# A change to a kernel

A Trainium2 kernel in raw Bass. Each change is traced through the code before it is run; then its result is given, and at the end why.

## The inputs

From the reference program:

~~~python
kernel_name = 'mk_gnn_ffn_d1_gnn_r32_d356f4'
~~~

The reference program's inputs, by name, type and shape:

~~~text
x: float32 [10000, 512]
src: int32 [10000]
dst: int32 [10000]
L0_gnn_W_self: float32 [3, 512, 512]
L0_gnn_W_neigh: float32 [3, 512, 512]
L0_gnn_b: float32 [3, 512]
L0_ffn_Wg: float32 [512, 8]
L0_ffn_W1: float32 [8, 512, 64]
L0_ffn_b1: float32 [8, 64]
L0_ffn_W2: float32 [8, 64, 512]
L0_ffn_b2: float32 [8, 512]
L0_ffn_ln_g: float32 [512]
L0_ffn_ln_b: float32 [512]
L0_ffn_out_g: float32 [512]
L0_ffn_out_b: float32 [512]
~~~

## The kernel

This version passes the check below. Parts that the changes do not touch are left out, as marked.

~~~python
from contextlib import ExitStack
import concourse.bass as bass
from concourse import mybir
ALU = mybir.AluOpType
ACT = mybir.ActivationFunctionType
AX = mybir.AxisListType
F32 = mybir.dt.float32
F16 = mybir.dt.float16
BF16 = mybir.dt.bfloat16
I32 = mybir.dt.int32
U32 = mybir.dt.uint32
P = 128
N = 10000
E = 10000
D = 512
KC = D // P
LAYERS = 3
# ... lines 18 to 20 left out
T = -(-E // EPT)
# ... lines 22 to 48 left out
GROUP = 4
# ... lines 50 to 53 left out
class Tile:
# ... lines 55 to 64 left out
    def slot(self, ring):
        return self.t % ring
    @property
    def group(self):
        return self.t // GROUP
    @property
    def place(self):
        return self.t % GROUP
    @property
    def ends_group(self):
        return self.place == GROUP - 1 or self.t == T - 1
    def landed(self, ring):
        before = self.run * ((T + ring - 1 - self.t % ring) // ring)
# ... lines 78 to 83 left out
def run_tiles(tiles, stages, run=0):
    offs = [o for o, _ in stages]
    run_steps(tiles, stages, -max(max(offs), 0), tiles - min(min(offs), 0), run)
# ... lines 87 to 95 left out
def after(eng, sem, n):
    if n > 0:
        eng.wait_ge(sem, n)
# ... lines 99 to 137 left out
        self.tr = sem("turned")
        self.ht = sem("ht")
        self.y = sem("y")
        self.yhi = sem("yhi")
        self.ylo = sem("ylo")
        self.sp = sem("own")
        self.sev = sem("self")
class FfnSems:
    def __init__(self, sem):
        self.out = [sem(f"f3_out{i}") for i in range(2)]
        self.x2 = sem("f3_x2")
        self.bnx = sem("f3_bnx")
        self.aggx = sem("f3_aggx")
        self.ssf = sem("f3_ssf")
        self.lnv = sem("f3_lnv")
        self.pw = sem("f3_pw")
        self.nb = sem("f3_nb")
        self.rest = sem("f3_rest")
        self.xn = sem("f3_xn")
        self.xhi = sem("f3_xhi")
        self.xlo = sem("f3_xlo")
        self.ht = [sem(f"f3_ht{i}") for i in range(HT_RING)]
        self.gate = sem("f3_gate")
        self.logit = sem("f3_logit")
        self.top = sem("f3_top")
        self.topi = sem("f3_topi")
        self.gap = sem("f3_gap")
        self.hot = sem("f3_hot")
        self.th = sem("f3_th")
        self.w48 = sem("f3_w48")
        self.pad = sem("f3_pad")
        self.wt = sem("f3_wt")
        self.wtt = sem("f3_wtt")
        self.up = sem("f3_up")
        self.gel = sem("f3_gel")
        self.spread = sem("f3_spread")
        self.hs = sem("f3_hs")
# ... lines 175 to 182 stand in the diff
        self.prior = [sem(f"f3_prior{i}") for i in range(2)]
        self.o = sem("f3_o")
def build(nc, x, src, dst, W_self, W_neigh, b, Wg, W1, b1, W2, b2, ln_g, ln_b, out_g, out_b, out):
    with ExitStack() as ctx:
        def sb(name, shape, dt=F32):
            return ctx.enter_context(nc.sbuf_tensor(name, shape, dt))
        def ps(name, shape, dt=F32):
            return ctx.enter_context(nc.psum_tensor(name, shape, dt))
        def sem(name):
            return ctx.enter_context(nc.semaphore(name))
        def dram(name, shape, dt):
            return nc.dram_tensor(name, shape, dt)
        Yd = [dram(f"y_rows{l}", [N, 2 * D], F16) for l in range(LAYERS)]
        Sd0 = dram("self_rows0", [N, D], F32)
        Sd = [None] + [dram(f"self_rows{l}", [SLOTS, D], F32) for l in (1, 2)]
        info = dram("node_info", [N, 2], F32)
        table = dram("slot_table", [SLOTS, 2], F32)
        NAMES = ["n0", "s0", "n1", "s1", "n2", "s2", "w1", "w2"]
        WT = {n: sb(f"w_{n}", [P, 2, KC, D], F16) for n in NAMES}
        wg16 = sb("wg16", [P, KC, 2 * EXPERTS], F16)
        b2s = sb("b2s", [P, D], F16)
        spread = sb("spread", [P, D], F16)
        iden_up = sb("iden_up", [P, P], F16)
        raw = sb("raw", [P, 2, KC, D])
        sq = sb("sq", [P, KC, D])
        ups = sb("ups", [P, 16])
        downs = sb("downs", [P, 16])
        nrm = sb("nrm", [P, 16])
        cmax = sb("cmax", [P, 16])
        bias = sb("bias", [P, LAYERS, D])
        b1b = sb("b1b", [P, D])
        ogb = sb("ogb", [P, D])
        obb = sb("obb", [P, D])
        wgr = sb("wgr", [P, KC, EXPERTS])
        wgs = sb("wgs", [P, KC, EXPERTS])
        bgb = sb("bgb", [P, EXPERTS])
        b2r = sb("b2r", [6 * EXPERTS, D])
# ... lines 220 to 227 left out
        bmat = sb("bmat", [P, KC, P])
# ... lines 229 to 264 left out
        SB = [sb(f"SB{i}", [P, D]) for i in range(2)]
# ... lines 266 to 341 left out
        ctx.enter_context(nc.allow_non_contiguous_dma(reason="the layernorm's gain and bias, as columns"))
# ... lines 343 to 345 left out
        f3 = FfnSems(sem)
        XR = [area[:, 16 * D + D * i:16 * D + D * (i + 1)] for i in range(X_RING)]
        def ring(at, n):
            return [area[:, at + D * i:at + D * (i + 1)] for i in range(n)]
        X2 = ring(0, X2_RING)
        XN = ring(16 * D, 2)
        GEL = ring(18 * D, 2)
        Z = ring(20 * D, 2)
        rawf = raw.rearrange("p a c n -> p (a c n)")
        OUT = [rawf[:, D * i:D * (i + 1)] for i in range(2)]
        FH = [rawf[:, D * (2 + i):D * (3 + i)].bitcast(F16).rearrange("p (a n) -> p a n", a=2) for i in range(2)]
        HS = [rawf[:, D * (4 + i):D * (5 + i)] for i in range(2)]
        HTR = []
        for name in ("n0", "s0"):
            flat = WT[name].rearrange("p a c n -> p (a c n)")
            HTR += [flat[:, 2 * D * i:2 * D * (i + 1)].rearrange("p (a c n) -> p a c n", a=2, c=KC) for i in range(4)]
        late = WT["n1"].rearrange("p a c n -> p (a c n)").bitcast(F32)
        late_at = [0]
        def lt(n, dt=F32, parts=P):
            at = late_at[0]
            late_at[0] = at + n
            v = late[0:parts, at:at + n]
            return v if dt is F32 else v.bitcast(dt)
        mvb = lt(4 * GROUP).rearrange("p (i t two) -> p i t two", i=2, two=2)
        vvb = lt(4 * GROUP).rearrange("p (i t two) -> p i t two", i=2, two=2)
        pwb = lt(4 * GROUP).rearrange("p (i t two) -> p i t two", i=2, two=2)
        nbb = lt(2 * GROUP).rearrange("p (i t) -> p i t", i=2)
        r2b = lt(4 * GROUP).rearrange("p (i t) -> p i t", i=4)
        ezb = lt(4 * GROUP).rearrange("p (i t) -> p i t", i=4)
        lgb = lt(2 * GROUP * EXPERTS).rearrange("p (i t e) -> p i t e", i=2, t=GROUP)
        gvb = lt(2 * GROUP * 8).rearrange("p (i t e) -> p i t e", i=2, t=GROUP)
        gib = lt(2 * GROUP * 8, U32).rearrange("p (i t e) -> p i t e", i=2, t=GROUP)
        gapb = lt(2 * GROUP).rearrange("p (i t) -> p i t", i=2)
        thb = lt(2 * GROUP).rearrange("p (i t) -> p i t", i=2)
        hotb = lt(4 * GROUP * EXPERTS).rearrange("p (i t k e) -> p i t k e", i=2, t=GROUP, k=2)
        prb = lt(2 * GROUP).rearrange("p (t k) -> p t k", k=2)
        phb = lt(GROUP, F16).rearrange("p (t k) -> p t k", k=2)
        plb = lt(2 * GROUP).rearrange("p (t k) -> p t k", k=2)
        W128 = lt(GROUP * P, F16).rearrange("p (i t n) -> p i t n", i=2, t=GROUP)
# ... lines 385 to 392 stand in the diff
        psW = psY[1]
        psO = psS
        def products(eng, acc, lhs, w, stop=True):
            n = 0
            for c in range(KC):
                for a, bpart in ((0, 0), (0, 1), (1, 0)):
                    mm = eng.matmul(acc, lhs[:, a, c, :], w[:, bpart, c, :], start=(n == 0),
                                    stop=(stop and n == 3 * KC - 1))
                    n += 1
            return mm
        @block.sync
        def _(sp):
            def load_weight(m):
                name = NAMES[m]
                if m >= 2:
                    sp.wait_ge(s_wlo, m - 1)
                    sp.wait_ge(s_whi, m - 1)
                to = raw[:, m % 2, :, :]
                if name == "w1":
                    for c in range(KC):
                        sp.dma_start(to[:, c, :].rearrange("p (e h) -> p e h", e=EXPERTS),
                                     W1[:, c * P:(c + 1) * P, :].rearrange("e p h -> p e h")).then_inc(s_wload[m % 2], 16)
                elif name == "w2":
                    w2f = W2.rearrange("e h d -> (e h) d")
                    for c in range(KC):
                        sp.dma_start(to[:, c, :], w2f[c * P:(c + 1) * P, :]).then_inc(s_wload[m % 2], 16)
                else:
                    w, l = M_OF[name]
                    for c in range(KC):
                        sp.dma_start(to[:, c, :], w[l, c * P:(c + 1) * P, :]).then_inc(s_wload[m % 2], 16)
            def small_loads():
                sp.dma_start(bcol[:, :], ln_b.rearrange("(c p) -> p c", p=P)).then_inc(s_bload, 16)
                sp.dma_start(gcol[:, :], ln_g.rearrange("(c p) -> p c", p=P)).then_inc(s_bload, 16)
                for l in range(LAYERS):
                    sp.dma_start(bias[:, l, :], b[l, :].partition_broadcast(P)).then_inc(s_bload, 16)
                sp.dma_start(b1b[:, :], b1.rearrange("e h -> (e h)").partition_broadcast(P)).then_inc(s_bload, 16)
                sp.dma_start(ogb[:, :], out_g.partition_broadcast(P)).then_inc(s_bload, 16)
                sp.dma_start(obb[:, :], out_b.partition_broadcast(P)).then_inc(s_bload, 16)
# ... lines 431 to 451 left out
            def store(t):
# ... lines 453 to 457 left out
                sp.dma_start(Sd0[bass.ds(t.t * P, rows), :], SB[t.slot(2)][0:rows, :]).then_inc(s.s2[t.slot(2)], 16)
# ... lines 459 to 461 left out
            for l in (1, 2):
# ... lines 463 to 470 left out
                def store_self(t, s=s, l=l):
                    sp.wait_ge(s.sev, (t + 1).n)
                    sp.dma_start(Sd[l][bass.ds(t.t * P, P), :], SB[t.slot(2)][:, :]).then_inc(s.s2[t.slot(2)], 16)
                if l == 1:
                    run_tiles(T, [(0, store_self)])
                else:
# ... lines 477 to 480 left out
                    run_tiles(T, [(0, store_self), (5, load_self), (2, out_bias)], 1)
# ... lines 482 to 487 left out
            def turn_x(t):
                t = t.own
                i, q = t.slot(2), t.slot(HT_RING)
                sp.wait_ge(f3.xhi, (t + 1).n)
                sp.wait_ge(f3.xlo, (t + 1).n)
                after(sp, f3.down, (t + (1 - HT_RING)).n)
# ... lines 494 to 496 left out
            run_tiles(T, [(6, load_self3), (-1, turn_x)], 2)
        @block.gpsimd
        def _(pool):
# ... lines 500 to 573 left out
            for l in (1, 2, 3):
# ... lines 575 to 581 left out
                def gather(t, s=s, l=l):
# ... lines 583 to 587 left out
                def by_node(t, s=s, l=l):
# ... lines 589 to 594 left out
                    to, frm = (Sl[i], Sd0) if l == 1 else (X[i], x)
                    pool.indirect_dma_start(to[:, :], None, frm[:, :],
                                            bass.IndirectOffsetOnAxis(ap=pinT[:, t.t:t.t + 1], axis=0),
                                            bounds_check=node_limit, oob_is_err=False
                                            ).then_inc((s.x if l == 1 else s.xg)[i], 16)
                def norm(t, s=s, l=l):
                    i = t.slot(2)
                    pool.wait_ge(s.ss, (t + 1).n)
                    after(pool, s.hlo, (t + -1).n)
                    pool.tensor_tensor(scl[:, i:i + 1], ssm[:, i:i + 1], halfpow[:, 1:2], ALU.pow).then_inc(s.sc, 1)
                def put_y(t, s=s, l=l):
                    i = t.slot(2)
                    pool.wait_ge(s.yhi, (t + 1).n)
                    pool.wait_ge(s.ylo, (t + 1).n)
                    pool.indirect_dma_start(Yd[l][:, :], bass.IndirectOffsetOnAxis(ap=poutT[:, t.t:t.t + 1], axis=0),
                                            YB[i][:, :], None, bounds_check=node_limit, oob_is_err=False
                                            ).then_inc(s.ys[i], 16)
                if l < 3:
                    st = [(6, gather), (0, put_y), (3, norm)]
                    if l == 1:
                        st.append((5, by_node))
                    run_tiles(T, st, l - 1)
            s = ph[3]
            def pow_of_group(t):
                t = t.own
                if not t.ends_group:
                    return
                g, k = t.group, t.place + 1
                i = g % 2
                pool.wait_ge(f3.lnv, g + 1)
                after(pool, f3.nb, g - 1)
                after(pool, f3.xn, GROUP * (g - 1))
                pool.tensor_tensor(pwb[:, i, 0:k, :], vvb[:, i, 0:k, :], powers[:, 0:k, :], ALU.pow).then_inc(f3.pw, 1)
            def norm3(t):
                i = t.slot(2)
                o = t.own
                pool.wait_ge(s.dv2, (t + 1).n)
                after(pool, f3.x2, (o + -1).n)
# ... lines 633 to 645 stand in the diff
                t = t.own
                i = t.slot(2)
                pool.wait_ge(f3.o, (t + 1).n)
                if t.t == 0:
                    for k in range(2):
                        pool.wait_ge(f3.prior[k], 16 * ((TN + 1 - k) // 2))
# ... lines 652 to 659 stand in the diff
        def _(act):
            act.wait_ge(s_const, 1)
            act.activation(junk[:, 0:P], ones[:, :], ACT.Square).then_inc(s_warm, 1)
            act.wait_ge(s_warm, 1)
            def squares(m):
                name = NAMES[m]
                act.wait_ge(s_wload[m % 2], 64 * (m // 2 + 1))
                if name == "w1":
                    act.wait_ge(s_wgain, 1)
                after(act, s_cn, m)
                act.activation(sqw, raw[:, m % 2, :, :], ACT.Square).then_inc(s_sq, 1)
                if name == "w2":
                    act.wait_ge(s_bload, 16 * 15)
                    act.activation(sqb2[:, :], b2r[0:EXPERTS, :], ACT.Square).then_inc(s_sqb, 1)
            def weight_hi(m):
                act.wait_ge(s_scale, m + 1)
                act.activation(WT[NAMES[m]][:, 0, :, :], raw[:, m % 2, :, :], ACT.Copy, scale=ups[:, m:m + 1]
                               ).then_inc(s_whi, 1)
            def gate_squares():
                act.wait_ge(s_wgain, 2)
                act.wait_ge(s_cn, 8)
                act.activation(sqw[:, 0, 0:KC * EXPERTS].rearrange("p (c e) -> p c e", c=KC), wgs[:, :, :], ACT.Square
                               ).then_inc(s_sq, 1)
            for m in range(N_FIRST):
                squares(m)
            s = ph[0]
            def hi0(t):
                i = t.slot(2)
                act.wait_ge(s.rr, (t + 1).n)
                after(act, s.tr, (t + -1).n)
                act.activation(HH[i][:, 0, :], R[i][:, :], ACT.Copy, scale=LN_UP).then_inc(s.hhi, 1)
            def yhi(t, l):
                i = t.slot(2)
                s = ph[l]
                act.wait_ge(s.y, (t + 1).n)
                if t.t >= 2:
                    act.wait_ge(s.ys[i], (t + -2).landed(2))
                k = Y_LN / (WUP * LN_UP) if l == 0 else Y_H / (WUP * H_UP)
                act.activation(YB[i][:, 0:D], psY[i][:, :], ACT.Copy, scale=k).then_inc(s.yhi, 1)
            def turn0(t):
# ... lines 700 to 702 left out
                act.activation(HT[i][:, :, :, :], psT[i][:, :, :, :], ACT.Copy).then_inc(s.ht, 1)
# ... lines 704 to 707 left out
            def carry_hi(t, l):
# ... lines 709 to 715 left out
                act.activation(G[o][0:1, 0:D], psA[0 if l == 3 else i][0:1, :], ACT.Copy, scale=1.0 / CARRY
# ... lines 717 to 726 left out
            def hhi(t, l):
# ... lines 728 to 732 left out
                act.activation(HH[i][:, 0, :], RR[i][:, :], ACT.Copy, scale=scl[:, i:i + 1]).then_inc(s.hhi, 1)
            def first_carry(l):
                act.wait_ge(ph[l].g[0], Tile(0, l - 1).landed(GRING))
                act.activation(G[0][0:1, :], G[0][0:1, :], ACT.Copy, scale=0.0).then_inc(ph[l].c0, 1)
            for l in (1, 2):
                first_carry(l)
                run_tiles(T, [(2, lambda t, l=l: hhi(t, l)), (0, lambda t, l=l: yhi(t, l)),
                                      (3, lambda t, l=l: carry_hi(t, l)), (3, lambda t, l=l: relu(t, l))], l - 1)
            first_carry(3)
            def carry_rest_in(t):
# ... lines 743 to 746 left out
                act.activation(G[o][0:1, D:2 * D], psA[0][0:1, :], ACT.Copy, scale=1.0 / CARRY
                               ).then_inc(ph[3].clo, 1)
            def sum_squares3(t):
                i = t.slot(2)
                act.wait_ge(ph[3].rr, (t + 1).n)
                after(act, f3.ssf, (t.own + -1).n)
                act.activation(junk[:, :], RR[i][:, :], ACT.Square, accum_out=ss[:, i:i + 1]).then_inc(ph[3].dv2, 1)
            def xn(t):
                t = t.own
                i, g = t.slot(2), t.group % 2
                act.wait_ge(f3.nb, t.group + 1)
                after(act, f3.xlo, (t + -1).n)
                act.activation(XN[i], X2[t.slot(X2_RING)], ACT.Identity, bias=nbb[:, g, t.place:t.place + 1],
                               scale=pwb[:, g, t.place, 0:1]).then_inc(f3.xn, 1)
            def xhi(t):
                t = t.own
                i = t.slot(2)
                act.wait_ge(f3.xn, (t + 1).n)
                if t.t >= 2:
                    act.wait_ge(f3.ht[(t + -2).slot(HT_RING)], (t + -2).landed(HT_RING))
                act.activation(HH[i][:, 0, :], XN[i], ACT.Copy).then_inc(f3.xhi, 1)
            def gate_tanh(t):
                t = t.own
                if not t.ends_group:
                    return
                g, k = t.group, t.place + 1
                act.wait_ge(f3.gap, g + 1)
                after(act, f3.w48, g - 1)
                act.activation(thb[:, g % 2, 0:k], gapb[:, g % 2, 0:k], ACT.Tanh, scale=0.5).then_inc(f3.th, 1)
            def weights_in(t):
                t = t.own
                i = t.slot(4)
                act.wait_ge(f3.wt, (t + 1).n)
                after(act, f3.down, (t + -3).n)
                act.activation(WTT[i][:, :], psWT[:, 0:P], ACT.Copy).then_inc(f3.wtt, 1)
            def gelu(t):
                t = t.own
                i = t.slot(2)
                act.wait_ge(f3.up, (t + 1).n)
# ... lines 786 to 791 stand in the diff
                act.wait_ge(f3.hs, (t + 1).n)
# ... lines 793 to 800 stand in the diff
            def link(ins):
                n[0] += 1
                ins.then_inc(s_dv, 1)
                dve.wait_ge(s_dv, n[0])
            dve.memset(eDi, -1).then_inc(s_epad, 1)
            dve.memset(eNi, -1).then_inc(s_epad, 1)
            dve.memset(eSi, 0).then_inc(s_epad, 1)
            dve.memset(zero, 0.0).then_inc(s_infoz, 1)
            link(dve.memset(tinit[:, :, 0:1], BIG))
            dve.memset(tinit[:, :, 1:2], 1.0).then_inc(s_infoz, 1)
            dve.wait_ge(s_const, 2)
            link(dve.tensor_copy(iden16[:, :], iden[:, :]))
            link(dve.tensor_copy(iota_row[:, :], iota_i[:, 0:P]))
            link(dve.tensor_copy(iota16[:, :], iota_i[:, 0:P]))
            link(dve.tensor_copy(ones16[:, :], ones[:, :]))
            link(dve.tensor_copy(iota127[:, :], iota_i[:, P:2 * P]))
            link(dve.tensor_copy(edge_no[:, :], iota_i[:, 2 * P:2 * P + EPT]))
            link(dve.tensor_copy(tile128[:, :], iota_i[:, 3 * P - 1:3 * P]))
            dve.tensor_copy(node_no[:, :], node_no_i[:, :]).then_inc(s_constv, 1)
            def scales(c, k):
                dve.wait_ge(s_nrm, k)
                if c == C["w1"]:
                    link(dve.tensor_reduce(small[:, 2:3], b1b[:, :], AX.X, ALU.max, apply_absolute_value=True))
                    link(dve.tensor_scalar(nrm[:, c:c + 1], small[:, 2:3], 1.0 / 32, nrm[:, c:c + 1], ALU.mult, ALU.max))
                bits = nrm[:, c:c + 1].bitcast(U32)
                link(dve.tensor_scalar(expo[:, :], bits, 0x7F800000, None, ALU.bitwise_and))
                link(dve.tensor_scalar(downs[:, c:c + 1], expo[:, :].bitcast(F32), 0.5 / WUP, None, ALU.mult))
                link(dve.tensor_scalar(ups[:, c:c + 1].bitcast(U32), expo[:, :], 0x7F800000, None, ALU.bitwise_xor))
                return dve.tensor_scalar(ups[:, c:c + 1], ups[:, c:c + 1], WUP, W2_MOST if c == C["w2"] else None,
                                         ALU.mult, *([ALU.min] if c == C["w2"] else []))
            dve.wait_ge(s_eload, 96)
            r1 = slice(0, EPT)
            link(dve.tensor_copy(eD[:, r1], eDi))
            link(dve.tensor_copy(eN[:, r1], eNi))
            link(dve.tensor_copy(eSRC[:, 1:P], eSi))
            link(dve.memset(eSRC[:, 0:1], 0.0))
            link(dve.tensor_tensor(eL[:, r1], eD[:, r1], eN[:, r1], ALU.not_equal))
            link(dve.tensor_tensor_scan(eCS[:, r1], ones[0:T, r1], eL[:, r1], 0.0, ALU.mult, ALU.add))
            link(dve.tensor_copy(stot, eCS[:, EPT - 1:EPT]))
            link(dve.tensor_tensor(eEX[:, r1], eCS[:, r1], eL[:, r1], ALU.subtract))
            link(dve.tensor_scalar(eT1[:, r1], eEX[:, r1], stot, None, ALU.is_lt))
            link(dve.scalar_tensor_tensor(eCOL[:, 1:P], eEX[:, r1], 1.0, eT1[:, r1], ALU.add, ALU.mult))
# ... lines 843 to 853 left out
            def edges():
# ... lines 855 to 857 left out
                link(dve.tensor_tensor(eDEG[:, 1:P], edge_no[0:T, :], eT1[:, r1], ALU.subtract))
                link(dve.memset(eDEG[:, 0:1], 1.0))
                link(dve.tensor_scalar(eSLOT[:, :], eCOL[:, :], tile128[0:T, 0:1], None, ALU.add))
                link(dve.scalar_tensor_tensor(eDST[:, 1:P], eD[:, r1], -BIG, eL[:, r1], ALU.add, ALU.mult))
                link(dve.memset(eDST[:, 0:1], 0.0))
                dve.tensor_scalar(eDST[:, :], eDST[:, :], BIG, None, ALU.add).then_inc(s_tab, 1)
# ... lines 864 to 872 left out
            def bias_columns():
                dve.wait_ge(s_bload, 16 * 15)
                for c in range(KC):
                    link(dve.tensor_scalar(bmat[:, c, :], ones[:, :], bcol[:, c:c + 1], None, ALU.mult))
# ... lines 877 to 883 left out
            def weight_lo(m):
# ... lines 885 to 887 left out
                dve.scalar_tensor_tensor(parts[:, 1, :, :].rearrange("p c n -> p (c n)"),
                                         raw[:, m % 2, :, :].rearrange("p c n -> p (c n)"), ups[:, m:m + 1],
                                         parts[:, 0, :, :].rearrange("p c n -> p (c n)"),
                                         ALU.mult, ALU.subtract).then_inc(s_wlo, 1)
            def gain():
# ... lines 893 to 896 left out
                link(dve.tensor_tensor(b1b[:, :], psA[1][:, :], b1b[:, :], ALU.add))
# ... lines 898 to 909 left out
            def gate_parts():
                link(scales(CG, 9))
                link(dve.tensor_scalar(wg16[:, :, 0:EXPERTS], wgs[:, :, :], ups[:, CG:CG + 1], None, ALU.mult))
                link(dve.scalar_tensor_tensor(wg16[:, :, EXPERTS:2 * EXPERTS], wgs[:, :, :], ups[:, CG:CG + 1],
                                              wg16[:, :, 0:EXPERTS], ALU.mult, ALU.subtract))
                c1 = C["w1"]
                link(dve.tensor_scalar(small[:, 3:4], nrm[:, c1:c1 + 1], ROOT_D, small[:, 2:3], ALU.mult, ALU.add))
# ... lines 917 to 921 left out
            def bias1_parts():
# ... lines 923 to 929 left out
                link(dve.tensor_tensor(sq[0:2, 1, :], sq[0:2, 0, :], b1h, ALU.subtract))
                link(dve.tensor_scalar(sq[0:2, 2, :], b1h, iden[0:2, 0:1], None, ALU.mult))
                link(dve.scalar_tensor_tensor(b1s[0:2, :], sq[0:2, 1, :], iden[0:2, 1:2], sq[0:2, 2, :], ALU.mult, ALU.add))
# ... lines 933 to 946 left out
            def bias2_parts():
# ... lines 948 to 962 left out
                link(dve.scalar_tensor_tensor(lo48, b2r[:, :], ups[0:rows, at], b2h, ALU.mult, ALU.subtract))
                link(dve.tensor_scalar(hi48, b2h, rowmask[:, 0:1], None, ALU.mult))
                link(dve.tensor_scalar(small[0:rows, 4:5], rowmask[:, 0:1], -1.0, 1.0, ALU.mult, ALU.add))
                link(dve.scalar_tensor_tensor(b2s[0:rows, :], lo48, small[0:rows, 4:5], hi48, ALU.mult, ALU.add))
# ... lines 967 to 973 left out
            def stats0(t):
# ... lines 975 to 977 left out
                dve.bn_stats(st6[:, :], XR[i]).then_inc(s.r, 1)
                dve.wait_ge(s.r, (t + 1).n)
                after(dve, s.rr, (t + (1 - X_RING)).n)
                dve.bn_aggr(mv[:, i, :], st6[:, :]).then_inc(s.dv, 1)
                dve.wait_ge(s.dv, (t + 1).n)
                after(dve, s.sc, (t + (1 - X_RING)).n)
                dve.tensor_scalar(ssm[:, i:i + 1], mv[:, i, 1:2], LN_EPS, None, ALU.add).then_inc(s.ss, 1)
            def norm0(t):
# ... lines 986 to 989 left out
                dve.tensor_scalar(R[i][:, :], XR[q], mv[:, q, 0:1], scl[:, q:q + 1], ALU.subtract, ALU.mult
                                  ).then_inc(s.rr, 1)
            def lo0(t):
# ... lines 993 to 995 left out
                dve.scalar_tensor_tensor(HH[i][:, 1, :], R[i][:, :], LN_UP, HH[i][:, 0, :], ALU.mult, ALU.subtract
# ... lines 997 to 1003 left out
            def ylo(t, l):
# ... lines 1005 to 1008 left out
                dve.scalar_tensor_tensor(YB[i][:, D:2 * D], psY[i][:, :], k, YB[i][:, 0:D], ALU.mult, ALU.subtract
                                         ).then_inc(s.ylo, 1)
            def sev(t, l):
# ... lines 1012 to 1017 left out
                dve.scalar_tensor_tensor(SB[i][:, :], psS[i][:, :], downs[:, c:c + 1], bias[:, l, :],
                                         ALU.mult, ALU.add).then_inc(s.sev, 1)
            def unplaced_nodes():
# ... lines 1021 to 1025 left out
                link(dve.tensor_tensor_scan(nCZ, ones[0:NP_, 0:NF], nZ, 0.0, ALU.mult, ALU.add))
                dve.tensor_copy(small[0:NP_, 5:6], nCZ[:, NF - 1:NF]).then_inc(s_tab, 1)
            def node_ranks():
                dve.wait_ge(s_tabp, 4)
                link(dve.tensor_copy(small[0:NP_, 6:7], psA[1][0:NP_, 0:1]))
                link(dve.tensor_scalar(S1, psA[1][0:NP_, 1:1 + T], 1.0, None, ALU.add))
                link(dve.tensor_tensor(Fj, iota127[0:NP_, 0:T], psA[1][0:NP_, 1 + T:1 + 2 * T], ALU.subtract))
                link(dve.tensor_tensor(nR, nCZ, nZ, ALU.subtract))
                link(dve.tensor_scalar(nR, nR, small[0:NP_, 6:7], None, ALU.add))
            def free_slots(t):
                at = (t + -STEP_SLOTS).t * NODES_A_STEP
                for k in range(at, min(at + NODES_A_STEP, NF)):
                    c = k - at
                    dve.scalar_tensor_tensor(junk[0:NP_, c * T:(c + 1) * T] if c < 6 else free_junk, Fj, nR[:, k:k + 1], S1,
                                             ALU.is_le, ALU.mult, accum_out=nSL[:, k:k + 1]).then_inc(s_free, 1)
            def slots_by_node():
                dve.wait_ge(s_free, NF)
                link(dve.tensor_tensor(nSL, nSL, nR, ALU.add))
                link(dve.tensor_tensor(nSL, nSL, nZ, ALU.mult))
                link(dve.tensor_tensor(nSL, nSL, nI[:, :, 0], ALU.add))
# ... lines 1046 to 1091 left out
            def carry_lo(t, l):
# ... lines 1093 to 1097 left out
                dve.scalar_tensor_tensor(G[o][0:1, D:2 * D], psA[0 if l == 3 else i][0:1, :], 1.0 / CARRY,
                                         G[o][0:1, 0:D], ALU.mult, ALU.subtract).then_inc(s.clo, 1)
            def combine(t, l):
# ... lines 1101 to 1110 left out
                dve.scalar_tensor_tensor(R[i][:, :], psA[0 if l == 3 else i][:, :], invs[:, l - 1, t.t:t.t + 1],
                                         Sl[i][:, :], ALU.mult, ALU.add).then_inc(s.r, 1)
            def sum_squares(t, l):
# ... lines 1114 to 1116 left out
                dve.scalar_tensor_tensor(junk[:, :], R[i][:, :], 0.0, R[i][:, :], ALU.max, ALU.mult,
                                         accum_out=ss[:, i:i + 1]).then_inc(s.dv2, 1)
# ... lines 1119 to 1125 left out
            def hlo(t, l):
# ... lines 1127 to 1129 left out
                dve.scalar_tensor_tensor(HH[i][:, 1, :], RR[i][:, :], scl[:, i:i + 1], HH[i][:, 0, :],
                                         ALU.mult, ALU.subtract).then_inc(s.hlo, 1)
            for l in (1, 2):
                run_tiles(T, [(5, lambda t, l=l: one_hot(t, l)), (1, lambda t, l=l: turn(t, l)),
# ... lines 1134 to 1138 left out
            def x2(t):
# ... lines 1140 to 1145 left out
                dve.scalar_tensor_tensor(X2[q], RR[i][:, :], scl[:, i:i + 1], X[i][:, :], ALU.mult, ALU.add
                                         ).then_inc(f3.x2, 1)
            def x2_stats(t):
                t = t.own
                dve.wait_ge(f3.x2, (t + 1).n)
                dve.bn_stats(st6[:, :], X2[t.slot(X2_RING)]).then_inc(f3.bnx, 1)
            def x2_mean_var(t):
                t = t.own
                dve.wait_ge(f3.bnx, (t + 1).n)
                dve.bn_aggr(mvb[:, t.group % 2, t.place, :], st6[:, :]).then_inc(f3.aggx, 1)
            def group_vars(t):
# ... lines 1157 to 1159 left out
                g, k = t.group, t.place + 1
# ... lines 1161 to 1163 left out
                dve.tensor_scalar(vvb[:, i, 0:k, 0], mvb[:, i, 0:k, 1], (1.0 + LN_EPS) / LN_UP ** 2, (LN_EPS / LN_UP) ** 2,
                                  ALU.mult, ALU.add)
                dve.tensor_scalar(vvb[:, i, 0:k, 1], mvb[:, i, 0:k, 1], LN_EPS, None, ALU.add).then_inc(f3.lnv, 1)
            def group_scales(t):
# ... lines 1168 to 1170 left out
                g, k = t.group, t.place + 1
                i, q = g % 2, g % 4
                dve.wait_ge(f3.pw, g + 1)
                after(dve, f3.xn, GROUP * (g - 1))
                after(dve, f3.zv, GROUP * (g - 3))
                link(dve.scalar_tensor_tensor(r2b[:, q, 0:k], pwb[:, i, 0:k, 1], 0.5 * CONF_UP / LN_UP, pwb[:, i, 0:k, 0],
                                              ALU.mult, ALU.mult))
                dve.scalar_tensor_tensor(ezb[:, q, 0:k], r2b[:, q, 0:k], downs[:, FINAL:FINAL + 1], r2b[:, q, 0:k],
# ... lines 1179 to 1181 left out
            def xlo(t):
                t = t.own
                i = t.slot(2)
                dve.wait_ge(f3.xhi, (t + 1).n)
                dve.tensor_tensor(HH[i][:, 1, :], XN[i], HH[i][:, 0, :], ALU.subtract).then_inc(f3.xlo, 1)
            def logits(t):
                t = t.own
                dve.wait_ge(f3.gate, (t + 1).n)
                dve.scalar_tensor_tensor(lgb[:, t.group % 2, t.place, :], psG[:, 0:EXPERTS], downs[:, CG:CG + 1], bgb[:, :],
                                         ALU.mult, ALU.add).then_inc(f3.logit, 1)
            def largest(t):
                t = t.own
                i, j = t.group % 2, t.place
                dve.wait_ge(f3.logit, (t + 1).n)
                dve.max(gvb[:, i, j, :], lgb[:, i, j, :]).then_inc(f3.top, 1)
            def largest_index(t):
                t = t.own
                i, j = t.group % 2, t.place
                dve.wait_ge(f3.top, (t + 1).n)
                dve.max_index(gib[:, i, j, :], gvb[:, i, j, :], lgb[:, i, j, :]).then_inc(f3.topi, 1)
            def gaps(t):
# ... lines 1203 to 1205 left out
                g, k = t.group, t.place + 1
# ... lines 1207 to 1209 left out
                dve.tensor_tensor(gapb[:, i, 0:k], gvb[:, i, 0:k, 0], gvb[:, i, 0:k, 1], ALU.subtract).then_inc(f3.gap, 1)
            def hots(t):
                t = t.own
                if not t.ends_group:
                    return
                g, k = t.group, t.place + 1
                i = g % 2
                dve.wait_ge(f3.topi, (t + 1).n)
                dve.tensor_tensor(hotb[:, i, 0:k, :, :],
                                  iota_row[:, 0:EXPERTS].unsqueeze(1).unsqueeze(1).to_broadcast([P, k, 2, EXPERTS]),
                                  gib[:, i, 0:k, 0:2].unsqueeze(3).to_broadcast([P, k, 2, EXPERTS]), ALU.is_equal
                                  ).then_inc(f3.hot, 1)
            def confidences(t):
                t = t.own
                if not t.ends_group:
                    return
                g, k = t.group, t.place + 1
                i, q = g % 2, g % 4
                dve.wait_ge(f3.th, g + 1)
                link(dve.scalar_tensor_tensor(prb[:, 0:k, 0], thb[:, i, 0:k], 1.0, r2b[:, q, 0:k], ALU.add, ALU.mult))
                link(dve.scalar_tensor_tensor(prb[:, 0:k, 1], r2b[:, q, 0:k], 2.0, prb[:, 0:k, 0], ALU.mult, ALU.subtract))
                link(dve.tensor_copy(phb[:, 0:k, :], prb[:, 0:k, :]))
                link(dve.tensor_tensor(plb[:, 0:k, :], prb[:, 0:k, :], phb[:, 0:k, :], ALU.subtract))
                dve.wait_ge(f3.hot, g + 1)
                after(dve, f3.wt, GROUP * (g - 1))
                for j in range(3):
                    part = plb if j == 2 else prb
                    w = dve.tensor_tensor(W128[:, i, 0:k, 2 * EXPERTS * j:2 * EXPERTS * (j + 1)].rearrange(
                        "p t (k e) -> p t k e", k=2), hotb[:, i, 0:k, :, :],
                                          part[:, 0:k, :].unsqueeze(3).to_broadcast([P, k, 2, EXPERTS]), ALU.mult)
                w.then_inc(f3.w48, 1)
            def hs(t):
                t = t.own
                i = t.slot(2)
                dve.wait_ge(f3.gel, (t + 1).n)
                dve.wait_ge(f3.spread, (t + 1).n)
                dve.scalar_tensor_tensor(HS[i], GEL[i], downs[:, CB:CB + 1], psW[:, :], ALU.mult, ALU.mult
                                         ).then_inc(f3.hs, 1)
            def flo(t):
                t = t.own
# ... lines 1250 to 1269 stand in the diff
                i = t.slot(2)
                dve.wait_ge(f3.o1, (t + 1).n)
                dve.wait_ge(f3.zr, (t + 1).n)
                if t.t >= 2:
                    dve.wait_ge(f3.out[i], (t + -2).landed(2))
                dve.scalar_tensor_tensor(OUT[i], Z[i], zr[:, i:i + 1], X2[t.slot(X2_RING)], ALU.mult, ALU.add
                                         ).then_inc(f3.o, 1)
# ... lines 1277 to 1283 stand in the diff
            pe.wait_ge(s_constv, 1)
            def tp(o, i, rows):
                return pe.transpose(o, i, iden[0:rows, 0:rows])
            def bias_products():
                m = C["w1"]
                pe.wait_ge(s_bm, 1)
                pe.wait_ge(s_wload[m % 2], 64 * (m // 2 + 1))
                for c in range(KC):
                    mm = pe.matmul(psA[1][:, :], bmat[:, c, :], raw[:, m % 2, c, :], start=(c == 0), stop=(c == KC - 1))
                mm.then_inc(s_ffb, 1)
                pe.wait_ge(s_cmax, m)
                for c in range(KC):
                    mm = pe.matmul(psA[0][:, 0:EXPERTS], bmat[:, c, :], wgr[:, c, :], start=(c == 0), stop=(c == KC - 1))
                mm.then_inc(s_ffb, 1)
            def square_sums(m):
                name = NAMES[m]
                pe.wait_ge(s_sq, m + 1)
                after(pe, s_cmax, m)
                for c in range(KC):
                    mm = pe.matmul(psA[0][:, :], ones16[:, :], sqw[:, c, :], start=(c == 0),
                                   stop=(c == KC - 1 and name != "w2"))
                if name == "w2":
                    pe.wait_ge(s_sqb, 1)
                    mm = pe.matmul(psA[0][:, :], ones16[0:EXPERTS, :], sqb2[:, :], start=False, stop=True)
                mm.then_inc(s_cn, 1)
            def gate_sums():
                pe.wait_ge(s_sq, 9)
                pe.wait_ge(s_cmax, 8)
                for c in range(KC):
                    mm = pe.matmul(psA[0][:, 0:EXPERTS], ones16[:, :], sqw[:, 0, EXPERTS * c:EXPERTS * (c + 1)], start=(c == 0),
                                   stop=(c == KC - 1))
                mm.then_inc(s_cn, 1)
            def counts_before():
                pe.wait_ge(s_tab, 4)
                pe.wait_ge(s_wgain, 1)
                pe.matmul(psA[1][0:NP_, 0:1], upper[0:NP_, 0:NP_], small[0:NP_, 5:6], start=True, stop=True)
                pe.matmul(psA[1][0:NP_, 1:1 + 2 * T], smat, iu, start=True, stop=True).then_inc(s_tabp, 1)
            def turn_nodes():
# ... lines 1322 to 1387 left out
            for l in (1, 2):
                run_tiles(T, [(0, lambda t, l=l: neigh(t, l)), (1, lambda t, l=l: turn(t, l)),
                                     (0, lambda t, l=l: own(t, l)), (3, lambda t, l=l: aggregate(t, l))], l - 1)
            def gate(t):
                t = t.own
                pe.wait_ge(f3.ht[t.slot(HT_RING)], t.landed(HT_RING))
                after(pe, f3.logit, t.t)
                products(pe, psG[:, 0:EXPERTS], HTR[t.slot(HT_RING)], wg16.rearrange("p c (a e) -> p a c e", a=2)
                         ).then_inc(f3.gate, 1)
            def turn_w(t):
                t = t.own
                pe.wait_ge(f3.w48, t.group + 1)
                after(pe, f3.wtt, t.t)
                pe.wait_ge(f3.pad, 1)
                pe.transpose(psWT[:, 0:P], W128[:, t.group % 2, t.place, :], iden16[:, :]).then_inc(f3.wt, 1)
            def up(t):
                t = t.own
                h = HTR[t.slot(HT_RING)]
                w = WT["w1"]
                after(pe, f3.gel, t.t)
                for m in range(KC):
                    cols = slice(m * P, (m + 1) * P)
                    first = True
                    for c in range(KC):
                        for a, bpart in ((0, 0), (1, 0), (0, 1)):
                            pe.matmul(psH[:, cols], w[:, bpart, c, cols], h[:, a, c, :], start=first, stop=False)
                            first = False
                    mm = pe.matmul(psH[:, cols], b1s[:, cols], c2row[:, :], start=False, stop=True)
                mm.then_inc(f3.up, 1)
            def spread_w(t):
                t = t.own
                pe.wait_ge(f3.wtt, (t + 1).n)
                after(pe, f3.hs, t.t)
                for m in range(KC):
                    mm = pe.matmul(psW[:, m * P:(m + 1) * P], spread[:, m * P:(m + 1) * P], WTT[t.slot(4)][:, :],
                                   start=True, stop=True)
                mm.then_inc(f3.spread, 1)
            def down(t):
                t = t.own
                i = t.slot(2)
                h = HTR[t.slot(HT_RING)]
                pe.wait_ge(f3.fhi, (t + 1).n)
                pe.wait_ge(f3.flo, (t + 1).n)
                after(pe, f3.o1, (t + -1).n)
                products(pe, psO[i][:, :], FH[i].rearrange("p a (c n) -> p a c n", c=KC), WT["w2"], stop=False)
                for a in range(2):
                    for c in range(KC):
                        pe.matmul(psO[i][:, c * P:(c + 1) * P], h[:, a, c, :], iden_up[:, :], start=False, stop=False)
                pe.matmul(psO[i][:, :], WTT[t.slot(4)][:, :], b2s[:, :], start=False, stop=True).then_inc(f3.down, 1)
            def carry_rest(t):
                if t.t == T - 1:
                    return
                o = (t + 1).slot(GRING)
                pe.wait_ge(s.r, (t + 1).n)
                pe.wait_ge(s.chi, (t + 1).n - t.run)
                pe.matmul(psA[0][:, :], minus[:, :], G[o][:, 0:D], start=False, stop=True,
                          skip_group_check=True).then_inc(f3.rest, 1)
            s = ph[3]
            run_tiles(T, [(4, lambda t: aggregate(t, 3)), (-9, down), (4, carry_rest), (-7, turn_w),
                          (-7, up), (-7, spread_w), (-2, gate)], 2)
_INS = ['x', 'src', 'dst', 'L0_gnn_W_self', 'L0_gnn_W_neigh', 'L0_gnn_b', 'L0_ffn_Wg', 'L0_ffn_W1', 'L0_ffn_b1',
        'L0_ffn_W2', 'L0_ffn_b2', 'L0_ffn_ln_g', 'L0_ffn_ln_b', 'L0_ffn_out_g', 'L0_ffn_out_b']
_OUTS = [((N, D), 'float32')]
def kernel(**inputs):
    import numpy as _np
    import concourse.bacc as _bacc
    from concourse import mybir as _mybir
    from concourse.bass_utils import run_bass_kernel_spmd as _run
    nc = _bacc.Bacc("TRN2", target_bir_lowering=False, num_devices=1)
    arrays, args = {}, []
    for name in _INS:
        a = _np.ascontiguousarray(inputs[name])
        arrays[f"in_{name}_dram"] = a
        args.append(nc.dram_tensor(f"in_{name}_dram", a.shape, _mybir.dt.from_np(a.dtype), kind="ExternalInput").ap())
    for i, (shape, dtype) in enumerate(_OUTS):
        dt = _mybir.dt.from_np(_np.dtype(dtype))
        args.append(nc.dram_tensor(f"out_{i}_dram", shape, dt, kind="ExternalOutput").ap())
    build(nc, *args)
    r = _run(nc, [arrays], core_ids=[0])
    return r.results[0]["out_0_dram"]
~~~

## The check

Each version is built for the chip and then run in the instruction-level simulator with its race detector on. The run must end, and the outputs must be finite and agree with the reference within bounds. A version can fail by a data race, a semaphore race, a deadlock, NaN or inf, wrong values, a read of memory that it has not written, or a refusal by the build. The simulator fills memory that was never written with NaN and refuses most reads of bytes that still belong to an earlier tile. The race detector takes semaphore waits and drains, with what follows from them, as order. Queue order serves between TensorE's matmuls and transposes, except in the row-tile case below; on another engine it does not order a compute instruction's write after an earlier compute instruction's read, whatever the distance. It also counts as data races, when nothing orders them, two engines on one PSUM bank and 32-partition quadrant, reads included; two matmuls from different row tiles of one tiling mode into one bank and quadrant; and two Pool instructions in which different Q7 cores both read or both write the same 16 partitions, the cores being counted from each operand's start partition. A wait on an engine's compute instruction covers its earlier compute instructions. Most reads of SBUF or PSUM bytes last written under another tensor's name are refused, padding included.

## Change 1, to the kernel above

~~~diff
--- before.py
+++ after.py
@@ -175,8 +175,9 @@
         self.fhi = sem("f3_fhi")
         self.flo = sem("f3_flo")
         self.down = sem("f3_down")
-        self.bnz = sem("f3_bnz")
-        self.aggz = sem("f3_aggz")
+        self.zsum = sem("f3_zsum")
+        self.zmean = sem("f3_zmean")
+        self.zdev = sem("f3_zdev")
         self.zv = sem("f3_zv")
         self.zr = sem("f3_zr")
         self.o1 = sem("f3_o1")
@@ -385,8 +386,10 @@
         WTT = [lt(P // 2, F16) for i in range(4)]
         zr = sb("zr", [P, 2])
         zv = sb("zv", [P, 2])
-        zm = sb("zm", [P, 2, 2])
-        st6b = sb("st6b", [P, 6])
+        sumz = sb("sumz", [P, 2])
+        zneg = sb("zneg", [P, 2])
+        ssz = sb("ssz", [P, 2])
+        z_junk = [bmat.rearrange("p c n -> p (c n)"), SB[0][:, :]]
         psWT = psT[1].rearrange("p a c n -> p (a c n)")
         psG = psA[1]
         psH = psY[0]
@@ -633,13 +636,20 @@
                 pool.tensor_scalar(ssm[:, i:i + 1], ss[:, i:i + 1], 1e-24, None, ALU.max).then_inc(f3.ssf, 1)
                 pool.wait_ge(f3.ssf, o.t + 1)
                 pool.tensor_tensor(scl[:, i:i + 1], ssm[:, i:i + 1], halfpow[:, 1:2], ALU.pow).then_inc(s.sc, 1)
+            def z_mean(t):
+                t = t.own
+                i = t.slot(2)
+                pool.wait_ge(f3.zsum, (t + 1).n)
+                after(pool, f3.zdev, (t + -1).n)
+                after(pool, f3.o1, (t + -1).n)
+                pool.tensor_scalar(zneg[:, i:i + 1], sumz[:, i:i + 1], -1.0 / D, None, ALU.mult).then_inc(f3.zmean, 1)
             def zr_of(t):
                 t = t.own
                 i = t.slot(2)
-                pool.wait_ge(f3.aggz, (t + 1).n)
+                pool.wait_ge(f3.zdev, (t + 1).n)
                 after(pool, f3.o, (t + -1).n)
-                pool.tensor_scalar(zv[:, i:i + 1], zm[:, i, 1:2], ezb[:, t.group % 4, t.place:t.place + 1], None, ALU.add
-                                   ).then_inc(f3.zv, 1)
+                pool.tensor_scalar(zv[:, i:i + 1], ssz[:, i:i + 1], 1.0 / D, ezb[:, t.group % 4, t.place:t.place + 1],
+                                   ALU.mult, ALU.add).then_inc(f3.zv, 1)
                 pool.wait_ge(f3.zv, (t + 1).n)
                 pool.tensor_tensor(zr[:, i:i + 1], zv[:, i:i + 1], halfpow[:, 1:2], ALU.pow).then_inc(f3.zr, 1)
             def put_out(t):
@@ -652,8 +662,8 @@
                 pool.indirect_dma_start(out[:, :], bass.IndirectOffsetOnAxis(ap=poutT[:, t.t:t.t + 1], axis=0),
                                         OUT[i], None, bounds_check=node_limit, oob_is_err=False, compute_op=ALU.add
                                         ).then_inc(f3.out[i], 16)
-            run_tiles(T, [(7, gather), (5, by_node), (4, norm3), (3, pow_of_group), (-9, zr_of),
-                          (-10, put_out)], 2)
+            run_tiles(T, [(7, gather), (5, by_node), (4, norm3), (3, pow_of_group), (-10, zr_of),
+                          (-9, z_mean), (-11, put_out)], 2)
             for i in range(2):
                 pool.wait_ge(f3.out[i], 16 * ((T + 1 - i) // 2))
         @block.scalar
@@ -786,6 +796,19 @@
                 after(act, f3.hs, (t + -1).n)
                 c = C["w1"]
                 act.activation(GEL[i], psH[:, :], ACT.Gelu_apprx_tanh, scale=downs[:, c:c + 1]).then_inc(f3.gel, 1)
+            def z_sum(t):
+                t = t.own
+                i = t.slot(2)
+                act.wait_ge(f3.down, (t + 1).n)
+                after(act, f3.zmean, (t + -1).n)
+                act.activation(z_junk[0], psO[i][:, :], ACT.Copy, accum_out=sumz[:, i:i + 1]).then_inc(f3.zsum, 1)
+            def z_deviations(t):
+                t = t.own
+                i = t.slot(2)
+                act.wait_ge(f3.zmean, (t + 1).n)
+                after(act, f3.zv, (t + -1).n)
+                act.activation(z_junk[1], psO[i][:, :], ACT.Square, bias=zneg[:, i:i + 1], accum_out=ssz[:, i:i + 1]
+                               ).then_inc(f3.zdev, 1)
             def fhi(t):
                 t = t.own
                 i = t.slot(2)
@@ -793,8 +816,8 @@
                 after(act, f3.down, (t + -1).n)
                 act.activation(FH[i][:, 0, :], HS[i], ACT.Copy).then_inc(f3.fhi, 1)
             run_tiles(T, [(4, lambda t: carry_hi(t, 3)), (-8, fhi), (4, lambda t: relu(t, 3)),
-                          (4, sum_squares3), (4, carry_rest_in), (-7, weights_in), (-1, xn), (-1, xhi),
-                          (-3, gate_tanh), (-7, gelu)], 2)
+                          (4, sum_squares3), (4, carry_rest_in), (-10, z_deviations), (-7, weights_in), (-1, xn),
+                          (-1, xhi), (-3, gate_tanh), (-7, gelu), (-9, z_sum)], 2)
         @block.vector
         def _(dve):
             n = [0]
@@ -1250,20 +1273,11 @@
                 i = t.slot(2)
                 dve.wait_ge(f3.fhi, (t + 1).n)
                 dve.tensor_tensor(FH[i][:, 1, :], HS[i], FH[i][:, 0, :], ALU.subtract).then_inc(f3.flo, 1)
-            def z_stats(t):
-                t = t.own
-                dve.wait_ge(f3.down, (t + 1).n)
-                dve.bn_stats(st6b[:, :], psO[t.slot(2)][:, :]).then_inc(f3.bnz, 1)
-            def z_mean_var(t):
-                t = t.own
-                dve.wait_ge(f3.bnz, (t + 1).n)
-                after(dve, f3.zv, (t + -1).n)
-                dve.bn_aggr(zm[:, t.slot(2), :], st6b[:, :]).then_inc(f3.aggz, 1)
             def z_gain(t):
                 t = t.own
                 i = t.slot(2)
-                dve.wait_ge(f3.aggz, (t + 1).n)
-                dve.scalar_tensor_tensor(Z[i], psO[i][:, :], zm[:, i, 0:1], ogb[:, :], ALU.subtract, ALU.mult
+                dve.wait_ge(f3.zdev, (t + 1).n)
+                dve.scalar_tensor_tensor(Z[i], psO[i][:, :], zneg[:, i:i + 1], ogb[:, :], ALU.add, ALU.mult
                                          ).then_inc(f3.o1, 1)
             def result(t):
                 t = t.own
@@ -1277,7 +1291,7 @@
             run_tiles(T, [(-8, hs), (3, x2), (2, group_scales), (-4, confidences), (3, x2_stats),
                           (4, lambda t: combine(t, 3)), (-3, logits), (-8, flo), (-3, largest), (3, x2_mean_var),
                           (-3, largest_index), (6, lambda t: one_hot(t, 3)), (-3, gaps), (3, group_vars),
-                          (-9, z_stats), (-3, hots), (-9, z_mean_var), (-10, result), (-9, z_gain), (-1, xlo)], 2)
+                          (-3, hots), (-11, result), (-10, z_gain), (-1, xlo)], 2)
         @block.tensor
         def _(pe):
             pe.wait_ge(s_const, 1)
~~~

### Trace

1. The diff, in order.
 - FfnSems: `bnz`, `aggz` leave; `zsum`, `zmean`, `zdev` arrive.
 - Buffers: `zm`, `st6b` leave; `sumz`, `zneg`, `ssz` arrive, plus `z_junk` over `bmat` and `SB[0]`.
 - Pool: `z_mean` is new; `zr_of` waits on `zdev` and divides by D; offsets become -10, -9, -11.
 - ACT: `z_sum` at -9 and `z_deviations` at -10, both reading `psO[i]`.
 - DVE: the two bn stages leave; `z_gain` adds `zneg` at -10; `result` moves to -11.

2. Values. `z_sum` gives the sum of 512 columns. `z_mean` multiplies by -1/D, so `zneg` is -mean. `Square` with `bias=zneg` accumulates (z-mean)², and `zr_of` computes that times 1/D plus `ezb`. This is the variance that `bn_aggr` gave, in the same scaled units. `z_gain` with `ALU.add` of -mean equals the old subtract. The signs agree.

3. Operands. ACT may read PSUM and write SBUF, and the outputs are fp32 [128,512]: `bmat` is KC*P = 512 columns and `SB[0]` is 512. `bias=zneg[:, i:i+1]` is a per-partition pointer, which ACTIVATE takes, as the Trainium skill states in "ScalarE: Activation LUTs". The accumulator output goes to a [P,1] fp32 slice. Pool touches only SBUF. Per partition, 10 fp32 leave and 6 arrive.

4. Does anything collide on the `psO[i]` bank? PE `down(t)` writes it. `z_sum(t)` waits `down` >= t+1. `z_deviations(t)` waits `zmean` >= t+1, which follows `zsum` >= t+1. `z_gain(t)` waits `zdev` >= t+1, so DVE starts after both ACT reads. `down(t+2)` waits `o1` >= t+1, hence `z_gain(t)` and both ACT reads. For t=0: `zsum` 1, `zmean` 1, `zdev` 1, `o1` 1, then `down(2)`. The bank × quadrant rule of "PSUM — Partial Sum Buffer" in the Trainium skill is met.

5. Small columns, two slots. `z_sum(t)` overwrites `sumz` of t-2 and waits `zmean` >= t-1, its reader. `z_mean(t)` overwrites `zneg` of t-2 and waits `zdev` >= t-1 and `o1` >= t-1, both readers. `z_deviations(t)` overwrites `ssz` of t-2 and waits `zv` >= t-1. `zr_of(t)` waits `o` >= t-1, and `result(t-2)` had waited `zr`, so its old read of `zv` by the pow is done too. For t=40 these are counts 39, naming tile 38. Closed.

6. Repeated writes of the junk rows. In ACT step k, `z_deviations(k-10)` precedes `z_sum(k-9)`. The former waits `zmean` of k-10, which waited `zsum` of k-10, so the previous `bmat` write is complete. For `SB[0]`, `z_deviations(t)` waits `zmean(t)`, from `zsum(t)`, issued on ACT after `z_deviations(t-1)`. A wait covers the earlier instructions, so this is ordered.

7. Does `z_gain(t)` overwrite `Z[i]` before `result(t-2)` has read it? DVE order within a step is `result(k-11)`, then `z_gain(k-10)`. Queue order does not serve here. `result(t-1)`, just before `z_gain(t)`, waits `o1` >= t, i.e. `z_gain(t-1)`, which was issued after `result(t-2)` in the previous step. At the end: step 88 has `result(77)` waiting `o1` >= 78, and `z_gain(77)` stood after `result(76)` in step 87; `z_gain(78)` may then overwrite slot 0. The swap of stages leaves the needed wait in place.

8. Is there a cycle at step k?
 - PE `down(k-9)` waits `fhi`, `flo` of k-9 (step k-1) and `o1` up to tile k-11 (DVE step k-1).
 - ACT `z_deviations(k-10)` waits `zmean` (Pool step k-1) and `zv` of k-12 (Pool step k-2).
 - ACT `z_sum(k-9)`, last, waits `down(k-9)`, early in PE step k.
 - Pool `zr_of(k-10)` waits ACT step k and `o` up to k-12 (DVE step k-1); `z_mean(k-9)` waits the end of ACT step k and `o1` up to k-11, DVE step k-1.
 - DVE `result(k-11)` waits `zr` from Pool step k-1.
 - `xn(k-1)` needs `pow_of_group`, which stands before the z stages on Pool.
 Tile 0: down, z_sum, z_mean in step 9; z_deviations, zr_of, z_gain in step 10; result and put_out in step 11. Tile 78 ends at step 89. No cycle in the printed waits.

9. Rings stretched by the later stages. `ezb` has four groups: `group_scales` for g runs in step 4g+1 and waits `zv` >= 4(g-3), last tile 4g-13, produced in Pool step 4g-3. Enough. `X2` now lives from offset 3 to -11. `x2(k+3)` precedes `result` in step k, so results reach k-12 and 15 slots are needed. The X2_RING line and the waits of `x2` are left out; the region runs from 0 to 16*D where `XN` starts, which has room for 16 slots. With 16 the overwritten tile is k-13. No shortage is shown.

10. Who last touched `bmat`? DVE wrote it in `bias_columns`, and PE read it in `bias_products` with `s_ffb` on each group. The `gain` code uses `psA[1]` afterwards, and run 2's `down` waits come after the weight preparation. The ACT write is far behind these chains. Nothing printed reads it later.

11. Who last touched `SB[0]`? In run 1 DVE `sev` writes it and SP `store_self` reads it by DMA into `Sd[2]`, incrementing `s2[0]`; tile 78 is the last in slot 0. `z_deviations(0)` needs that DMA landed. The Trainium skill, "DMA: Bandwidth & Descriptors", gives no order except the completion semaphore. `load_self3` reads `Sd[2]`, so it must wait on those stores, and its data reach `combine`, `x2` and at last `down`. Whether the first load waits for all stores or only its own tile's is in left-out lines. This is the one access with no closing line printed.

12. Weighing: arithmetic, PSUM order, column reuse, `Z` reuse and stage order all close. The riskiest new access is the ACT write into `SB[0]` against the last `store_self` DMA; its wait lies in omitted `load_self3` code, and no printed line shows it absent. Second is the X2 ring depth, whose region allows the extra step. Within the new chain, the riskiest read is ACT on `psO[i]`, closed by `act.wait_ge(f3.down, (t + 1).n)` and by `z_gain` waiting `zdev`. The forecast is a pass, with a data race as the chief alternative.

Verdict before the run: it passes the check (chance of passing: 66 in 100).

### Result

The version passed the check. It also gave the right result on a Trainium2 chip.

## Why change 1 passed

A near version failed with a data race:

~~~text
PsumBankConflict: PSUM bank conflict (core 0): DVE READ(psS0) and the earlier Activation READ(psS0) both use PSUM bank 6, partitions 0-31, and nothing orders them: the earlier instruction is Activation instruction #979 and engine DVE is only synchronized with Activation instructions through #975.
Prior Instruction I-8304 : ACT Activation wait:S[f3_zmean]>=1 out=[dt.float32@SB0_set:[[512, 128], [1, 512]], dt.float32@ssz_set:[[2, 128], [1, 1]]] in=[dt.float32@psS0_set:[[512, 128], [1, 512]], dt.float32@zneg_set:[[2, 128], [1, 1]], 1, 0] func=ActivationFunctionType.Square  update:S[f3_zdev]++1
[cut]
~~~

From that version to this one:

~~~diff
--- before.py
+++ after.py
@@ -1277,5 +1277,5 @@
                 t = t.own
                 i = t.slot(2)
-                dve.wait_ge(f3.zmean, (t + 1).n)
+                dve.wait_ge(f3.zdev, (t + 1).n)
                 dve.scalar_tensor_tensor(Z[i], psO[i][:, :], zneg[:, i:i + 1], ogb[:, :], ALU.add, ALU.mult
                                          ).then_inc(f3.o1, 1)
@@ -1444,5 +1444,4 @@
                 pe.wait_ge(f3.flo, (t + 1).n)
                 after(pe, f3.o1, (t + -1).n)
-                after(pe, f3.zdev, (t + -1).n)
                 products(pe, psO[i][:, :], FH[i].rearrange("p a (c n) -> p a c n", c=KC), WT["w2"], stop=False)
                 for a in range(2):
~~~

The easiest place to break is the bank of `psO[i]`, which three engines now use. PE fills it in `down`. ACT then reads it in `z_sum` and `z_deviations`, and DVE reads it in `z_gain`. By the check's rule, two engines on one bank and quadrant need an order even when both only read. The Trainium skill's page "PSUM — Partial Sum Buffer" states the same for the chip.

`z_deviations(t)` increments `zdev`, and `z_gain(t)` starts with `dve.wait_ge(f3.zdev, (t + 1).n)`, so DVE starts after both ACT reads. That wait also protects the next write. `down(t+2)` has `after(pe, f3.o1, (t + -1).n)`, which needs `z_gain(t)`, and that instruction already waited for the Square.

The near version waited on `zmean` there. That covers the operand `zneg` and the earlier `z_sum`, but not the Square, which starts from the same `zmean` count. The message shows this. ACT I-8304, which waits `S[f3_zmean]>=1` and updates `S[f3_zdev]`, reads `psS0` in bank 6. DVE is synchronized only through Activation #975, short of #979. The DVE instruction is not printed; it is likely `z_gain(0)`. With `o1` not implying `zdev`, that version also needed its own `zdev` wait in `down`, which is redundant here.

The trace in hindsight. Step 4 decided it: it chained `down`, `zsum`, `zmean`, `zdev` and `o1`, and it named the wait that the near version lacked. Step 12 repeats that line.

Recounted: 39 increments name tile 38; tile 78 ends at step 89; `X2` spans 15 tiles, k+3 down to k-11, in room for 16.

Step 11 rested on left-out lines and inferred that `load_self3` "must wait on those stores". Step 9 left the `X2_RING` value open, and step 10 gave the order on `bmat` only in outline. The pass shows no race or wrong value from these three under the check, though it does not show which line orders them. The right result on the chip is reported separately.

To carry over. When statistics of a PSUM tile move to another engine, check that each other engine that reads the tile waits for the last of those reads, and not only for the semaphore of the operand it needs. Two reads of one bank and quadrant by different engines already conflict.
